# A change to a kernel

A Trainium2 kernel in raw Bass. Each change is traced through the code before it is run; then its result is given, and at the end why.

## The inputs

The reference program's inputs, by name, type and shape:

~~~text
x: float32 [4, 512, 256]
ctx_1024: float32 [4, 1601, 256]
L0_attn_Wq: float32 [256, 1024]
L0_attn_Wk: float32 [256, 1024]
L0_attn_Wv: float32 [256, 1024]
L0_attn_Wo: float32 [1024, 256]
L0_attn_bo: float32 [256]
L0_attn_rel_pos_bias: float32 [16, 256]
L0_xattn_Wq: float32 [256, 256]
L0_xattn_bq: float32 [256]
L0_xattn_Wkv: float32 [512, 256]
L0_xattn_bkv: float32 [512]
L0_xattn_q_gamma: float32 [16]
L0_xattn_k_gamma: float32 [16]
L0_ffn_classifier_weight: float32 [40, 256]
L0_ffn_e_score_correction_bias: float32 [40]
L0_ffn_gate_up_proj: float32 [40, 256, 256]
L0_ffn_down_proj: float32 [32, 256, 128]
~~~

## The kernel

This version passes the check below. Parts that the changes do not touch are left out, as marked.

~~~python
from contextlib import ExitStack
import concourse.bass as bass
from concourse import mybir
F32 = mybir.dt.float32
F32R = mybir.dt.float32r
I32 = mybir.dt.int32
ALU = mybir.AluOpType
ACT = mybir.ActivationFunctionType
AX = mybir.AxisListType
P = 128
B, T, D = 4, 512, 256
KD = D // P
TT = T // P
H = 16
# ... lines 15 to 19 left out
M_KEYS = 1601
XD = D // H
E_ROUTED, E_ALL, TOP_K, INTER = 32, 40, 6, 128
ROUTE_SCALE = 2.5
TILES = B * TT
# ... lines 25 to 27 left out
class Chain:
    def __init__(self, eng, sem):
        self.eng, self.sem, self.n = eng, sem, 0
    def then_wait(self, ins):
        self.n += 1
        ins.then_inc(self.sem, 1)
        self.eng.wait_ge(self.sem, self.n)
def rsqrt(dve, chain, out, x, tmp, done=None):
    chain.then_wait(dve.tensor_scalar(out.bitcast(I32), x.bitcast(I32), -0.5, float(RSQRT_MAGIC),
                                      ALU.mult, ALU.add))
    for step in range(3):
        chain.then_wait(dve.scalar_tensor_tensor(out=tmp, in0=out, scalar=-0.5, in1=out,
                                                 op0=ALU.mult, op1=ALU.mult))
        chain.then_wait(dve.tensor_tensor(tmp, tmp, x, ALU.mult))
# ... lines 42 to 45 left out
        else:
            chain.then_wait(last)
def layernorm(dve, chain, out, x, tiles, stats, mean_var, var, rstd, tmp, done=None):
    for t in range(tiles):
        last = dve.bn_stats(stats[:, t, :], x[:, t, :])
    chain.then_wait(last)
    for t in range(tiles):
        last = dve.bn_aggr(mean_var[:, t, :], stats[:, t, :])
    chain.then_wait(last)
    chain.then_wait(dve.tensor_scalar(var, mean_var[:, 0:tiles, 1], LN_EPS, None, ALU.add))
# ... lines 56 to 62 left out
def self_attention(nc, x, wq, wk, wv, wo, bo, bias_rev, ext_scratch, x1):
# ... lines 64 to 73 left out
    with ExitStack() as ctx:
        def sb(name, shape, dt=F32):
            return ctx.enter_context(nc.sbuf_tensor("sa_" + name, shape, dt))
# ... lines 77 to 79 left out
        def sem(name):
            sems.append(ctx.enter_context(nc.semaphore("sa_" + name)))
            return sems[-1]
# ... lines 83 to 89 left out
        xn = sb("xn", [P, TT, D])
# ... lines 91 to 93 left out
        q_hi = [[sb(f"q_hi{i}{a}", [P, T], F32R) for a in range(2)] for i in range(2)]
        q_lo = [[sb(f"q_lo{i}{a}", [P, T], F32R) for a in range(2)] for i in range(2)]
# ... lines 96 to 132 left out
        raw = [ot[:, 0:4, :], ot[:, 4:8, :], v_sb[:, 0:2, :]]
        raw = [r.rearrange("p a b -> p (a b)") for r in raw]
        with nc.Block() as block:
            @block.sync
            def _(sp):
                sp.dma_start(xn[:], x[0].rearrange("(t p) d -> p t d", p=P)).then_inc(x0_in, 16)
# ... lines 139 to 168 left out
            def _(act):
                for c in range(KD):
                    act.wait_ge(xt0_psum, c + 1)
                    act.activation(xt_hi[:, c, :], ptr[c][:], ACT.Copy).then_inc(xt0_hi_ready, 1)
# ... lines 173 to 242 left out
        with nc.Fori(0, B) as b:
            with nc.Block() as block:
# ... lines 245 to 253 left out
                def _(pool):
# ... lines 255 to 258 left out
                    for p in range(PAIRS):
# ... lines 260 to 263 left out
                        pool.tensor_copy(recip_wide[:, :, :].rearrange("p r (a d) -> p r a d", a=2),
                                         cols.rearrange("p (a r) -> p r a", a=2).unsqueeze(3)
                                         .to_broadcast([P, TT, 2, DH])).then_inc(recip_wide_ready, 1)
                @block.tensor
                def _(pe):
# ... lines 269 to 335 left out
                    for u in range(2 * TT):
                        t, half = divmod(u, 2)
# ... lines 338 to 370 left out
                def _(act):
# ... lines 372 to 379 left out
                    def part_k(p):
                        act.wait_ge(qk_psum, 2 * p + 2)
                        act.activation(k_hi[p % 2][:], pj[1][:], ACT.Copy).then_inc(qk_hi_ready, 1)
# ... lines 383 to 394 left out
                    for s in range(STEPS + PER_PAIR):
# ... lines 396 to 402 left out
                        if 0 <= t < STEPS and t % 2 == 1:
# ... lines 404 to 407 left out
                            act.activation(pt_blocks(h, r), turned(t), ACT.Copy).then_inc(pt_odd, 1)
                        if (s - LAG_OT) % PER_PAIR == PER_PAIR - 1 and s >= LAG_OT:
# ... lines 410 to 413 left out
                            act.activation(recip_bc[:], pr[:], ACT.Copy).then_inc(r_ready, 1)
                    for c in range(KD):
                        act.wait_ge(xt_psum, c + 1)
                        act.activation(xt_hi[:, c, :], ptr[c][:], ACT.Copy).then_inc(xt_hi_ready, 1)
                @block.vector
                def _(dve):
# ... lines 420 to 427 left out
                    def low_k(p):
                        dve.wait_ge(qk_hi_ready, 2 * p + 2)
                        dve.tensor_tensor(k_lo[p % 2][:], pj[1][:], k_hi[p % 2][:].bitcast(F32),
                                          ALU.subtract).then_inc(qk_lo_ready, 1)
# ... lines 432 to 446 left out
                    dve.wait_ge(toep_in, 16 * H // TOEP_HEADS)
                    for s in range(STEPS + PER_PAIR):
# ... lines 449 to 466 left out
                        if (s - LAG_OT) % PER_PAIR == PER_PAIR - 1 and s >= LAG_OT:
# ... lines 468 to 470 left out
                            dve.tensor_tensor(ot[:, p, :], po[:], recip_bc[:], ALU.mult
                                              ).then_inc(ot_ready, 1)
                    dve.wait_ge(x_next_in, 16)
                    layernorm(dve, chain, xn, xn, TT, stats, mean_var, var[:], rstd[:], tmp[:]
                              ).then_inc(xn_ready, 1)
                    dve.wait_ge(x_bo_ready, 1)
                    for t in range(TT):
                        if t == TT - 1:
                            for c in range(KD):
                                dve.wait_ge(xt_hi_ready, c + 1)
                                dve.tensor_tensor(xt_lo[:, c, :], ptr[c][:],
                                                  xt_hi[:, c, :].bitcast(F32), ALU.subtract)
                        dve.wait_ge(y_psum, t + 1)
                        dve.tensor_tensor(x_sb[:, t, :], y_banks[t][:, 0:D], x_sb[:, t, :], ALU.add
# ... lines 485 to 491 left out
def cross_attention(nc, x1, ctx_t, wq_t, bq, wkv_t, bkv, q_gamma, k_gamma, x2):
    SAFE = 40.0
    ROWS = 2 * XD
    QUADS = H // 4
    KT = -(-M_KEYS // P)
    GROUPS = [(0, 4), (4, 8), (8, 12), (12, KT)]
    KB_OF = [0, 1, 0, 2]
    SLOTS = QUADS * KT
    LAG_PV = 2
    RING = 6
    TURNED = 3
# ... lines 503 to 505 left out
    PLAN = [("kv", 0), ("kv", 1), ("kv", 2), ("kv", 3), ("o", 0), ("x", 0), ("x", 1), ("kv", 4),
            ("q", 0), ("q", 1), ("kv", 5), None, ("kv", 6), ("kt", 0), ("kt", 1), ("kv", 7),
            ("kt", 2), ("o", 0), ("kv", 8), ("kt", 3), ("kv", 9), ("kv", 10), ("kv", 11), ("kv", 12),
            ("qt", 0), ("qt", 1), ("qt", 2), ("qt", 3), ("kt", 4), ("kt", 5), ("o", 0), ("kt", 6),
            ("kt", 7), ("kt", 8), ("kt", 9), ("kt", 10), ("kt", 11), ("kt", 12), ("qt", 4), ("qt", 5),
            ("qt", 6), ("qt", 7), None, ("o", 0), None, None, None, None, None, None, None, None]
    RMS_AT = [4, 16, 23, 26]
    NORM_K_AT = [7, 8, 9, 10, 19, 20, 21, 22, 26, 27, 28, 29, 30]
    SPLIT_AFTER = 3
    CUTS = -(-KT // 2)
    CUT_AT = {4: 2, 6: 3, 12: 4, 17: 5, 21: 6}
    CUT_NEXT_AT = {31: 0, 33: 1}
    SQUARE_Q_AT = 10
# ... lines 519 to 521 left out
    CUT_Q_AT = [16, 29]
# ... lines 523 to 529 left out
    def rows_of(c):
        return min(P, M_KEYS - c * P)
    def quad(j):
        b, r = divmod(j, SLOTS)
        return b, r // KT, r % KT, rows_of(r % KT)
    def slots_of(b):
        return range(O_AT + 1) if b == B else range(SLOTS)
    def step_of(b, s):
        step = PLAN[s]
        if step is None or step[0] == "o" and not (b >= 0 and b * SLOTS + s > KT):
            return None
        if step[0] != "o" and b + 1 >= B:
            return None
        return step
    fill_at, bank_at, left_by, holder = {}, {}, {}, {}
    act_out, dve_out, prepared, before = {}, {}, {}, {}
    n_act = n_dve = 0
    for b in range(-1, B + 1):
        for s in slots_of(b):
            group = (b * SLOTS + s - LAG_PV) // KT
            if group >= 0 and (b * SLOTS + s - LAG_PV) % KT == 0:
                left_by[group] = holder.get(6 + group % 2)
            if step_of(b, s) is None:
                continue
            kind, i = step_of(b, s)
# ... lines 555 to 558 left out
            if kind in ("kt", "qt") or b < 0 and kind == "x":
# ... lines 560 to 565 left out
    def fill_of(batch, kind, i):
        return fill_at[batch - 1, PLAN.index((kind, i))]
    with ExitStack() as ctx:
        def sb(name, shape, dt=F32):
            return ctx.enter_context(nc.sbuf_tensor("xa_" + name, shape, dt))
        sems = []
        def sem(name):
            sems.append(ctx.enter_context(nc.semaphore("xa_" + name)))
            return sems[-1]
        ident = sb("ident", [P, P])
        ones = sb("ones", [P, P], F32R)
        wq_sb = sb("wq", [P, KD, D])
        wkv_hi = sb("wkv_hi", [P, KD, 2 * D], F32R)
        wkv_lo = sb("wkv_lo", [P, KD, 2 * D], F32R)
        bq_row = sb("bq", [P, D])
        bkv_row = sb("bkv", [P, 2 * D])
        gammas = sb("gammas", [P, 2, XD])
        gain = sb("gain", [P, XD])
        bound = sb("bound", [P, 1])
        unsafe = sb("unsafe", [P, 1], I32)
        x_sb = sb("x", [P, TT, D])
        xn = sb("xn", [P, TT, D])
        xt = sb("xt", [P, KD, T])
        qb = sb("qb", [P, 2, TT, D // 2])
# ... lines 590 to 596 stand in the diff
        k_aug = [sb(f"k_aug{i}", [P, QUADS, M_KEYS + 1], F32R) for i in range(2)]
        q_aug = [sb(f"q_aug{i}", [P, Q_RING, T], F32R) for i in range(2)]
        q_shift = sb("q_shift", [P, QUADS, T], F32R)
        v_one = [sb(f"v_one{i}", [P, KT, H, XD + 1]) for i in range(2)]
        probs = sb("probs", [P, RING, 2, T])
        maxima = sb("maxima", [P, H, TT, 2])
        o_sb = sb("o", [P, T])
        o_norm = sb("o_norm", [P, TT, 4, XD])
# ... lines 605 to 610 left out
        square_sum = [sb(f"square_sum{i}", [P, 4 * H]) for i in range(2)]
        rms = [sb(f"rms{i}", [P, 4 * H]) for i in range(4)]
        rms_q = sb("rms_q", [P, TT * H])
        rms_tmp = [sb(f"rms_tmp{i}", [P, 4 * H]) for i in range(2)]
        q_hi = xt[:].rearrange("p c t -> p (c t)").rearrange("p (t d) -> p t d", t=TT).bitcast(F32R)
        q_heads = qb[:].rearrange("p a t (h d) -> p (a t h) d", d=XD)
        wkv_raw = x_sb[:].rearrange("p t d -> p (t d)").rearrange("p (c n) -> p c n", c=KD)
        banks = ctx.enter_context(nc.psum_tensor("xa_banks", [P, 8, 512], F32))
        wkv_in = sem("wkv_in")
        w_in = sem("w_in")
        ctx_in = [sem("ctx_in0"), sem("ctx_in1")]
# ... lines 622 to 627 left out
        wkv_ready = sem("wkv_ready")
        ct0_hi_done = sem("ct0_hi_done")
        ct_ready = sem("ct_ready")
        xn_ready = sem("xn_ready")
        prep_psum = sem("prep_psum")
        prep_out = sem("prep_out")
        prep_out_act = sem("prep_out_act")
# ... lines 635 to 640 stand in the diff
        q_tok_ready = sem("q_tok_ready")
        max_psum = sem("max_psum")
        max_ready = sem("max_ready")
        shift_zeroed = sem("shift_zeroed")
        shift_tok_ready = sem("shift_tok_ready")
        shift_psum = sem("shift_psum")
        shift_ready = sem("shift_ready")
        s_psum = sem("s_psum")
        probs_ready = sem("probs_ready")
        pv_done = sem("pv_done")
        o_ready = sem("o_ready")
        x_bv_ready = sem("x_bv_ready")
# ... lines 653 to 658 stand in the diff
            if act_out[f]:
                eng.wait_ge(prep_out_act, act_out[f])
            if dve_out[f]:
                eng.wait_ge(prep_out, dve_out[f])
        with nc.Block() as block:
            @block.sync
            def _(sp):
                def load(batch, g):
                    i, lo, n = (CUTS * batch + g) % 2, 2 * g * P, cut_size(g)
                    if CUTS * batch + g >= 2:
                        sp.wait_ge(ct_ready, CUTS * batch + g - 1)
                    sp.dma_start(raw[i][:, :, 0:n], ctx_t[batch].rearrange("(c p) m -> p c m", p=P)
                                 [:, :, lo:lo + n]).then_inc(ctx_in[i], 16)
# ... lines 672 to 676 left out
                load_x(xn, 0, x_norm_in)
# ... lines 678 to 687 left out
                for b in range(-1, B + 1):
                    nb = b + 1
                    for s in slots_of(b):
                        if nb < B and s in LOAD_AT:
                            load(nb, LOAD_AT[s])
# ... lines 693 to 699 left out
                        if nb + 1 < B and s == LOAD_X_AT:
                            sp.wait_ge(q_ready, nb + 1)
                            load_x(xn, nb + 1, x_norm_in)
                        if nb + 1 < B and s in LOAD_NEXT_AT:
                            load(nb + 1, LOAD_NEXT_AT[s])
                sp.wait_ge(x2_out, 16 * B)
            @block.gpsimd
            def _(pool):
                chain = Chain(pool, pool_chain)
                def cut(batch, g):
                    i, n, count = (CUTS * batch + g) % 2, cut_size(g), CUTS * batch + g
                    pool.wait_ge(ctx_in[i], 16 * (count // 2 + 1))
                    before_b, before_g = divmod(count - 2, CUTS)
                    pool.wait_ge(prep_psum, fill_of(before_b, "kv", min(2 * before_g + 1, KT - 1)) + 1)
                    chain.then_wait(pool.tensor_copy(ct_hi[i][:, :, 0:n], raw[i][:, :, 0:n]))
                    pool.tensor_tensor(ct_lo[i][:, :, 0:n], raw[i][:, :, 0:n],
                                       ct_hi[i][:, :, 0:n].bitcast(F32), ALU.subtract
                                       ).then_inc(ct_ready, 1)
# ... lines 718 to 734 stand in the diff
                    if c >= TURNED:
                        pool.wait_ge(prep_psum, fill_of(batch, "kt", c - TURNED) + 1)
                    elif batch >= 1:
                        pool.wait_ge(prep_psum, fill_of(batch - 1, "kt", KT + c - TURNED) + 1)
                    heads = kb[KB_OF[g]][0:m, i, :].rearrange("p (h d) -> p h d", h=H)
                    chain.then_wait(pool.tensor_copy(k_tok[slot][0:m, :, 0:XD], heads))
                    pool.tensor_tensor(k_tok[slot][0:m, :, XD:ROWS], heads,
                                       k_tok[slot][0:m, :, 0:XD].bitcast(F32), ALU.subtract
                                       ).then_inc(k_tok_ready, 1)
                def cut_q(batch, half):
                    if half == 0:
                        pool.wait_ge(q_ready, batch + 1)
                    else:
                        pool.wait_ge(prep_psum, fill_of(batch, "qt", 3) + 1)
                    n = TT * H // 2
                    twice = (q_heads[:, half * n:(half + 1) * n, :].unsqueeze(2)
                             .to_broadcast([P, n, 2, XD]))
                    hi, lo = (q.rearrange("p t (h a d) -> p (t h) a d", a=2, d=XD)
                              for q in (q_hi, q_lo[:]))
                    chain.then_wait(pool.tensor_copy(hi, twice))
                    pool.tensor_tensor(lo, twice, hi.bitcast(F32), ALU.subtract
                                       ).then_inc(q_tok_ready, 1)
                chain.then_wait(pool.memset(ident[:], 0.0))
                chain.then_wait(pool.memset(sq[:, 0, 0:P], 0.0))
# ... lines 759 to 762 left out
                for j in range(4):
                    chain.then_wait(pool.memset(sq[ROWS * j:ROWS * j + 1, 0, 0:P], 1.0))
                pool.tensor_copy(ones[:], sq[:, 0, 0:P]).then_inc(const_ready, 1)
                for v in v_one:
                    last = pool.memset(v[:, :, :, XD:XD + 1], 1.0)
                last.then_inc(const_ready, 1)
                for b in range(-1, B + 1):
                    nb = b + 1
                    for s in slots_of(b):
                        step = step_of(b, s)
                        if step is not None and step[0] == "o":
                            g = (b * SLOTS + s) // KT - 1
                            if g % QUADS == 0:
                                pool.wait_ge(x_bv_ready, g // QUADS + 1)
                            wait_out(pool, fill_at[b, s])
                            cols = x_sb[:, :, (g % QUADS) * 4 * XD:(g % QUADS + 1) * 4 * XD]
                            pool.tensor_tensor(cols, cols, o_norm[:].rearrange("p t j d -> p t (j d)"),
                                               ALU.add).then_inc(x2_part, 1)
                        if 0 <= b < B and s == STORE_AT:
                            pool.wait_ge(x_in, 16 * (b + 1))
                            pool.tensor_tensor(x_sb[:], x_sb[:],
                                               bkv_row[:, D:2 * D].unsqueeze(1).to_broadcast([P, TT, D]),
# ... lines 785 to 794 stand in the diff
                            cut(nb, CUT_AT[s])
                        if s == SQUARE_Q_AT:
                            wait_out(pool, fill_of(nb, "q", 1))
                            pool.tensor_tensor(xn[:].rearrange("p t (h d) -> p (t h) d", d=XD),
# ... lines 799 to 806 stand in the diff
                    m, count, i = rows_of(c), CUTS * batch + c // 2, c % 2
                    pe.wait_ge(ct_ready, count + 1)
                    n = 0
                    for k in range(KD):
                        for u, w in ((ct_hi, wkv_hi), (ct_hi, wkv_lo), (ct_lo, wkv_hi)):
                            last = pe.matmul(banks[0:m, bank, :], u[count % 2][:, k, i * P:i * P + m],
                                             w[:, k, :], start=(n == 0), stop=(n == 3 * KD - 1))
                            n += 1
                    return last
                def turn_k(batch, c, bank):
                    m = rows_of(c)
                    pe.wait_ge(k_tok_ready, batch * KT + c + 1)
                    for g in range(QUADS):
                        last = pe.transpose(banks[:, bank, g * P:g * P + m],
                                            k_tok[(batch * KT + c) % TURNED][0:m, 4 * g:4 * g + 4, :]
# ... lines 822 to 824 left out
                def turn_x(batch, c, bank):
                    pe.wait_ge(xn_ready, batch + 1)
                    for t in range(TT):
                        last = pe.transpose(banks[:, bank, t * P:(t + 1) * P],
                                            xn[:, t, c * P:(c + 1) * P], ident[:])
                    return last
                def project_q(batch, half, bank):
                    wait_out(pe, fill_of(batch, "x", 1))
                    if batch == 0:
                        pe.wait_ge(w_in, 80)
                    for i in range(2):
                        t = 2 * half + i
                        for c in range(KD):
                            last = pe.matmul(banks[:, bank, i * D:(i + 1) * D],
# ... lines 839 to 841 left out
                def turn_q(batch, n, bank):
                    half, g, part = n // 4, n // 2 % 2, (q_hi, q_lo)[n % 2]
                    pe.wait_ge(q_tok_ready, 2 * batch + half + 1)
                    for t in range(TT):
                        last = pe.transpose(banks[:, bank, t * P:(t + 1) * P],
                                            part[:, t, g * P:(g + 1) * P].bitcast(F32), ident[:])
# ... lines 848 to 853 left out
                def prepare(b, s):
                    step = step_of(b, s)
                    if step is None:
                        return
                    kind, i = step
                    f = fill_at[b, s]
                    if before[f] is not None:
                        wait_out(pe, before[f])
                    group = (b * SLOTS + s - LAG_PV) // KT
                    if group >= 1:
                        pe.wait_ge(o_ready, group)
                    if kind == "kv":
                        last = keys_values(b + 1, i, bank_at[f])
                    elif kind == "kt":
# ... lines 868 to 872 left out
                    elif kind == "qt":
                        last = turn_q(b + 1, i, bank_at[f])
                    else:
                        last = turn_heads((b * SLOTS + s) // KT - 1, bank_at[f])
                    last.then_inc(prep_psum, 1)
                def scores(j, shifted):
# ... lines 879 to 885 left out
                    for k, q in enumerate(parts):
                        for i in range(4):
                            rows = slice(ROWS * i, ROWS * (i + 1))
# ... lines 889 to 894 left out
                def times_v(j):
                    b, g, c, m = quad(j)
                    group = j // KT
                    pe.wait_ge(probs_ready, 2 * j + 2)
                    if c == 0:
                        if group >= 2:
                            pe.wait_ge(o_ready, group - 1)
                        if left_by[group] is not None:
                            wait_out(pe, left_by[group])
                    for i in range(4):
                        last = pe.matmul(banks[32 * i:32 * i + XD + 1, 6 + group % 2, :],
                                         v_one[b % 2][0:m, c, 4 * g + i, :],
                                         probs[0:m, (2 * j + i // 2) % RING, i % 2, :],
                                         start=(c == 0), stop=(c == KT - 1))
                    last.then_inc(pv_done, 1)
                def largest(b):
                    if b >= 1:
                        pe.wait_ge(probs_ready, 2 * SLOTS * b)
                    for n in range(2 * H * TT):
                        h, t, half = n // (2 * TT), n // 2 % TT, n % 2
                        count = 2 * H * TT * b + n
                        if count >= 2:
                            pe.wait_ge(max_ready, count - 1)
                        rows = slice(ROWS * (h % 4), ROWS * (h % 4 + 1))
                        for i in range(2):
                            at = SPAN_AT[2 * half + i]
# ... lines 921 to 926 left out
                    for t in range(TT):
# ... lines 928 to 930 left out
                        for g in range(QUADS):
                            last = pe.transpose(banks[:, 4 + t % 2, g * P:(g + 1) * P],
                                                k_tok[t % 2][:, 4 * g:4 * g + 4, :]
# ... lines 934 to 936 left out
                def run(b, shifted):
                    for s in slots_of(b):
                        j = b * SLOTS + s
                        if 0 <= b < B:
                            scores(j, shifted)
                        if 0 <= j - LAG_PV < B * SLOTS:
# ... lines 943 to 958 left out
            def _(act):
                act.wait_ge(wkv_in, 16)
                act.activation(wkv_hi[:], wkv_raw, ACT.Copy).then_inc(wkv_hi_done, 1)
                for g in range(2):
                    act.wait_ge(ctx_in[g], 16)
                    act.activation(ct_hi[g][:], raw[g][:], ACT.Copy).then_inc(ct0_hi_done, 1)
                def evacuate(b, s):
                    step = step_of(b, s)
                    if step is None or not (step[0] in ("kt", "qt") or b < 0 and step[0] == "x"):
                        return
                    kind, i = step
                    nb, f = b + 1, fill_at[b, s]
                    act.wait_ge(prep_psum, f + 1)
                    if kind == "kt":
                        m = rows_of(i)
                        act.activation(k_aug[nb % 2][:, :, i * P:i * P + m],
                                       banks[:, bank_at[f], :].rearrange("p (g k) -> p g k", g=QUADS)
                                       [:, :, 0:m], ACT.Copy).then_inc(prep_out_act, 1)
                    elif kind == "x":
                        act.activation(xt[:, i, :], banks[:, bank_at[f], :], ACT.Copy
                                       ).then_inc(prep_out_act, 1)
# ... lines 980 to 987 stand in the diff
                            if n >= RING:
                                act.wait_ge(pv_done, (n - RING) // 2 + 1)
                            act.activation(probs[0:m, n % RING, :, :],
                                           banks[0:m, 2 * (n % 3):2 * (n % 3) + 2, :], ACT.Exp
                                           ).then_inc(probs_ready, 1)
                        evacuate(b, s)
            @block.vector
            def _(dve):
                chain = Chain(dve, dve_chain)
                def newton(out, x, tmp, done=None):
                    chain.then_wait(dve.scalar_tensor_tensor(out=tmp, in0=out, scalar=-0.5, in1=out,
                                                             op0=ALU.mult, op1=ALU.mult))
                    chain.then_wait(dve.tensor_tensor(tmp, tmp, x, ALU.mult))
                    last = dve.scalar_tensor_tensor(out=out, in0=tmp, scalar=1.5, in1=out,
                                                    op0=ALU.add, op1=ALU.mult)
                    if done is not None:
                        last.then_inc(done, 1)
                    else:
                        chain.then_wait(last)
                def rms_part(part, squares, total, out, tmp, done):
                    if part == 0:
                        chain.then_wait(dve.tensor_reduce(total, squares, AX.X, ALU.add))
                        chain.then_wait(dve.tensor_scalar(total, total, 1.0 / XD, RMS_EPS,
                                                          ALU.mult, ALU.add))
                    elif part == 1:
                        chain.then_wait(dve.tensor_scalar(out.bitcast(I32), total.bitcast(I32), -0.5,
                                                          float(RSQRT_MAGIC), ALU.mult, ALU.add))
                        newton(out, total, tmp)
                    else:
                        newton(out, total, tmp)
                        newton(out, total, tmp, done)
                def rms_k(batch, g, part):
                    lo, hi = GROUPS[g]
                    m, n = rows_of(lo), (hi - lo) * H
                    if part == 0:
# ... lines 1023 to 1029 stand in the diff
                    step = step_of(b, s)
                    if step is None or step[0] in ("kt", "qt") or b < 0 and step[0] == "x":
                        return
                    kind, i = step
                    nb, f = b + 1, fill_at[b, s]
                    bank = bank_at[f]
                    if kind == "kv":
                        m, g = rows_of(i), i // 4
                        if i % 4 == 0 and g == 2:
                            dve.wait_ge(k_tok_ready, nb * KT + GROUPS[0][1])
                        elif i % 4 == 0 and nb >= 1:
                            dve.wait_ge(k_tok_ready, (nb - 1) * KT + GROUPS[g + 2 if g == 0 else g][1])
                        dve.wait_ge(prep_psum, f + 1)
                        dve.tensor_tensor(kb[KB_OF[g]][0:m, i % 4, :], banks[0:m, bank, 0:D],
                                          bkv_row[0:m, 0:D], ALU.add).then_inc(k_out, 1)
                        dve.tensor_copy(v_one[nb % 2][0:m, i, :, 0:XD],
                                        banks[0:m, bank, D:2 * D].rearrange("p (h d) -> p h d", h=H)
                                        ).then_inc(prep_out, 1)
                        return
                    dve.wait_ge(prep_psum, f + 1)
                    if kind == "kt":
                        m = rows_of(i)
                        dve.tensor_copy(k_aug[nb % 2][:, :, i * P:i * P + m],
# ... lines 1053 to 1056 left out
                    elif kind == "q":
                        dve.tensor_tensor(qb[:, :, 2 * i:2 * i + 2, :],
                                          banks[:, bank, :].rearrange("p (t a d) -> p a t d", t=2, a=2),
                                          bq_row[:].rearrange("p (a d) -> p a d", a=2).unsqueeze(2)
                                          .to_broadcast([P, 2, 2, D // 2]), ALU.add
                                          ).then_inc(prep_out, 1)
                    elif kind == "qt":
                        dve.tensor_copy(q_aug[i % 2][:, (4 * nb + i // 2) % Q_RING, :], banks[:, bank, :]
                                        ).then_inc(prep_out, 1)
                    else:
                        group = (b * SLOTS + s) // KT - 1
                        heads = banks[:, bank, :].rearrange("p (t j d) -> p t j d", t=TT, j=4)
                        chain.then_wait(dve.reciprocal(rec[:], heads[:, :, :, XD:XD + 1]
# ... lines 1070 to 1072 left out
                        dve.tensor_tensor(o_norm[:], heads[:, :, :, 0:XD],
                                          rec[:].unsqueeze(3).to_broadcast([P, TT, 4, XD]), ALU.mult
                                          ).then_inc(prep_out, 1)
                def normalise_x(batch):
                    dve.wait_ge(x_norm_in, 16 * (batch + 1))
                    layernorm(dve, chain, xn, xn, TT, stats, mean_var, var[:], rstd[:], tmp[:]
                              ).then_inc(xn_ready, 1)
                def shift(b):
                    for n in range(2 * H * TT):
                        h, t, half = n // (2 * TT), n // 2 % TT, n % 2
                        dve.wait_ge(max_psum, 2 * H * TT * b + n + 1)
                        dve.tensor_reduce(maxima[:, h, t, half:half + 1],
                                          banks[:, 2 * (n % 2):2 * (n % 2) + 2, 0:SPAN],
                                          AX.XY, ALU.max).then_inc(max_ready, 1)
                    dve.wait_ge(max_ready, 2 * H * TT * (b + 1))
                    for t in range(TT):
                        dve.memset(k_tok[t % 2][:].bitcast(F32), 0.0).then_inc(shift_zeroed, 1)
                        dve.wait_ge(shift_zeroed, TT * b + t + 1)
                        dve.tensor_reduce(k_tok[t % 2][:, :, 0:1], maxima[:, :, t, :], AX.X, ALU.max,
                                          negate=True).then_inc(shift_tok_ready, 1)
                        dve.wait_ge(shift_psum, TT * b + t + 1)
# ... lines 1094 to 1099 stand in the diff
                for g in range(2):
                    dve.wait_ge(ct0_hi_done, g + 1)
                    dve.tensor_tensor(ct_lo[g][:], raw[g][:], ct_hi[g][:].bitcast(F32),
                                      ALU.subtract).then_inc(ct_ready, 1)
                    if g == 0:
                        normalise_x(0)
                dve.wait_ge(w_in, 80)
                chain.then_wait(dve.tensor_tensor(gain[:], gammas[:, 0, :], gammas[:, 1, :], ALU.mult))
                chain.then_wait(dve.tensor_reduce(bound[:], gain[:], AX.X, ALU.max,
                                                  apply_absolute_value=True))
                dve.tensor_scalar(unsafe[:], bound[:], SAFE / 4.0, None, ALU.is_gt)
                dve.tensor_scalar(gain[:], gain[:], float(XD) ** -0.5, None, ALU.mult
                                  ).then_inc(gain_done, 1)
                dve.wait_ge(gain_done, 1)
                risk = dve.value_load(unsafe[0:1, 0:1], min_val=0, max_val=1)
                for b in range(-1, B + 1):
                    nb = b + 1
                    if 0 <= b < B:
                        with dve.If(risk > 0):
                            shift(b)
                        with dve.Else():
# ... lines 1121 to 1126 stand in the diff
                            dve.wait_ge(pv_done, j + 1)
                            dve.tensor_copy(o_sb[:], banks[:, 6 + group % 2, :]
                                            ).then_inc(o_ready, 1)
                        if nb >= B:
                            continue
                        for g, at in enumerate(RMS_AT):
                            if 0 <= s - at < 3:
                                rms_k(nb, g, s - at)
                        if 0 <= s - RMS_Q_AT < 3:
                            if s == RMS_Q_AT:
                                dve.wait_ge(q_sq_ready, nb + 1)
                            rms_part(s - RMS_Q_AT, xn[:].rearrange("p t (h d) -> p (t h) d", h=H),
                                     square_sum[1][:], rms_q[:], rms_tmp[1][:], None)
                        if s == NORM_Q_AT:
                            chain.then_wait(dve.tensor_tensor(
                                q_heads, q_heads, rms_q[:].unsqueeze(2).to_broadcast([P, TT * H, XD]),
                                ALU.mult))
                        if s == GAIN_Q_AT:
                            dve.tensor_tensor(q_heads, q_heads, gain[:].unsqueeze(1)
                                              .to_broadcast([P, TT * H, XD]), ALU.mult
                                              ).then_inc(q_ready, 1)
                        if s == NORM_X_AT and nb + 1 < B:
                            normalise_x(nb + 1)
        nc.all_engine_barrier(sems_to_clear=range(sems[0].num, sems[-1].num + 1))
def experts(nc, x2, cls_t, score_bias, gate_up_t, down_t, out):
# ... lines 1152 to 1156 left out
    with ExitStack() as ctx:
        def sb(name, shape, dt=F32):
            return ctx.enter_context(nc.sbuf_tensor("mo_" + name, shape, dt))
        sems = []
        def sem(name):
            sems.append(ctx.enter_context(nc.semaphore("mo_" + name)))
            return sems[-1]
        ident = sb("ident", [P, P])
        acc = sb("acc", [P, TILES, D])
        xn = sb("xn", [P, TILES, D])
# ... lines 1167 to 1185 left out
        dn_raw = [sb(f"dn_raw{i}", [P, D]) for i in range(2)]
        gu_hi = [sb(f"gu_hi{i}", [P, KD, 2 * INTER], F32R) for i in range(2)]
        gu_lo = [sb(f"gu_lo{i}", [P, KD, 2 * INTER], F32R) for i in range(2)]
        dn_hi = [sb(f"dn_hi{i}", [P, D], F32R) for i in range(2)]
        dn_lo = [sb(f"dn_lo{i}", [P, D], F32R) for i in range(2)]
# ... lines 1191 to 1194 left out
        banks = ctx.enter_context(nc.psum_tensor("mo_banks", [P, 8, 512], F32))
# ... lines 1196 to 1223 left out
        with nc.Block() as block:
# ... lines 1225 to 1249 left out
            def _(pool):
# ... lines 1251 to 1255 left out
                def low(done, i):
                    pool.wait_ge(w_hi_ready, done + 1)
                    pool.tensor_tensor(gu_lo[i][:], gu_raw[i][:], gu_hi[i][:].bitcast(F32), ALU.subtract)
                    pool.tensor_tensor(dn_lo[i][:], dn_raw[i][:], dn_hi[i][:].bitcast(F32), ALU.subtract
# ... lines 1260 to 1266 left out
            def _(pe):
                pe.wait_ge(ident_ready, 1)
                for n in range(KD * B):
                    c, g = n % KD, n // KD
                    pe.wait_ge(xn_ready, g + 1)
                    for t in range(TT):
                        last = pe.transpose(banks[:, n, t * P:(t + 1) * P],
                                            xn[:, TT * g + t, c * P:(c + 1) * P], ident[:])
# ... lines 1275 to 1332 left out
            def _(act):
                act.wait_ge(router_in, 32)
                act.activation(cls_hi[:], cls[:], ACT.Copy).then_inc(cls_ready, 1)
# ... lines 1336 to 1346 left out
                def front(turn, j):
# ... lines 1348 to 1351 left out
                    act.activation(h_hi[j % 2][:], hidden[j % 2][:], ACT.Copy).then_inc(h_hi_ready, 1)
                def cut(turn, i):
                    act.wait_ge(gu_in[i], turn * 32 + 32)
                    act.activation(gu_hi[i][:], gu_raw[i][:], ACT.Copy)
                    act.activation(dn_hi[i][:], dn_raw[i][:], ACT.Copy).then_inc(w_hi_ready, 1)
                def step(turn, j, last=False):
# ... lines 1358 to 1373 left out
            def _(dve):
# ... lines 1375 to 1393 left out
                chain.then_wait(last)
# ... lines 1395 to 1400 left out
                chain.then_wait(dve.tensor_reduce(var[:], scores[:], AX.X, ALU.add))
                chain.then_wait(dve.reciprocal(rstd[:], var[:]))
                chain.then_wait(dve.tensor_tensor(scores[:], scores[:],
                                                  rstd[:].unsqueeze(2).to_broadcast([P, TILES, E_ALL]),
                                                  ALU.mult))
                chain.then_wait(dve.tensor_tensor(choice[:, :, 0:E_ALL], scores[:],
# ... lines 1407 to 1410 left out
                chain.then_wait(last)
                for t in range(TILES):
                    last = dve.match_replace(left[:, t, :], top[:, t, :], choice[:, t, :], -HUGE)
                chain.then_wait(last)
                chain.then_wait(dve.tensor_tensor(left[:, :, 0:E_ALL], left[:, :, 0:E_ALL],
                                                  choice[:, :, 0:E_ALL], ALU.not_equal))
                chain.then_wait(dve.scalar_tensor_tensor(
                    out=weights[:].rearrange("p e t -> p t e"), in0=left[:, :, 0:E_ALL],
                    scalar=ROUTE_SCALE, in1=scores[:], op0=ALU.mult, op1=ALU.mult))
                chain.then_wait(dve.tensor_reduce(
# ... lines 1421 to 1426 left out
                def front(turn, j):
# ... lines 1428 to 1432 left out
                    dve.tensor_tensor(hidden[j % 2][:], banks[:, 2 * (j % 2) + 1, :], silu[j % 2][:],
                                      ALU.mult).then_inc(h_ready, 1)
                    dve.wait_ge(h_hi_ready, turn * PER_TURN + (j + 1))
                    dve.tensor_tensor(h_lo[j % 2][:], hidden[j % 2][:], h_hi[j % 2][:].bitcast(F32),
                                      ALU.subtract).then_inc(h_lo_ready, 1)
# ... lines 1438 to 1502 left out
~~~

## The check

Each version is built for the chip and then run in the instruction-level simulator with its race detector on. The run must end, and the outputs must be finite and agree with the reference within bounds. A version can fail by a data race, a semaphore race, a deadlock, NaN or inf, wrong values, a read of memory that it has not written, or a refusal by the build. The simulator fills memory that was never written with NaN and refuses most reads of bytes that still belong to an earlier tile. The race detector takes semaphore waits and drains, with what follows from them, as order. Queue order serves between TensorE's matmuls and transposes, except in the row-tile case below; on another engine it does not order a compute instruction's write after an earlier compute instruction's read, whatever the distance. It also counts as data races, when nothing orders them, two engines on one PSUM bank and 32-partition quadrant, reads included; two matmuls from different row tiles of one tiling mode into one bank and quadrant; and two Pool instructions in which different Q7 cores both read or both write the same 16 partitions, the cores being counted from each operand's start partition. A wait on an engine's compute instruction covers its earlier compute instructions. Most reads of SBUF or PSUM bytes last written under another tensor's name are refused, padding included.

## Change 1, to the kernel above

~~~diff
--- before.py
+++ after.py
@@ -590,7 +590,7 @@
         q_lo = sb("q_lo", [P, TT, D], F32R)
         k_tok = [sb(f"k_tok{i}", [P, H, ROWS], F32R) for i in range(TURNED)]
         kb = [sb(f"kb{i}", [P, n, D]) for i, n in enumerate((4, 4, 1))]
-        sq = sb("sq", [P, 4, D])
+        sq = sb("sq", [P, 5, D])
         raw = [sb(f"raw{i}", [P, KD, 2 * P]) for i in range(2)]
         ct_hi = [sb(f"ct_hi{i}", [P, KD, 2 * P], F32R) for i in range(2)]
         ct_lo = [sb(f"ct_lo{i}", [P, KD, 2 * P], F32R) for i in range(2)]
@@ -635,6 +635,9 @@
         k_out = sem("k_out")
         sq_ready = sem("sq_ready")
         rms_ready = sem("rms_ready")
+        kn_ready = sem("kn_ready")
+        k0_hi_done = sem("k0_hi_done")
+        q0_hi_done = sem("q0_hi_done")
         k_tok_ready = sem("k_tok_ready")
         q_sq_ready = sem("q_sq_ready")
         q_ready = sem("q_ready")
@@ -653,6 +656,8 @@
         x2_part = sem("x2_part")
         dve_chain = sem("dve_chain")
         pool_chain = sem("pool_chain")
+        def sq_at(c):
+            return 4 if c == KT - 1 else c % 4
         def cut_size(g):
             return min(M_KEYS - 2 * g * P, 2 * P)
         def wait_out(eng, f):
@@ -718,17 +723,17 @@
                 def square_k(batch, c):
                     m, g, i = rows_of(c), c // 4, c % 4
                     pool.wait_ge(k_out, batch * KT + c + 1)
-                    if i == 0 and batch * 4 + g >= 1:
+                    if i == 0 and c < KT - 1 and batch * 4 + g >= 1:
                         pool.wait_ge(rms_ready, batch * 4 + g)
-                    pool.tensor_tensor(sq[0:m, i, :], kb[KB_OF[g]][0:m, i, :], kb[KB_OF[g]][0:m, i, :],
+                    pool.tensor_tensor(sq[0:m, sq_at(c), :], kb[KB_OF[g]][0:m, i, :], kb[KB_OF[g]][0:m, i, :],
                                        ALU.mult).then_inc(sq_ready, 1)
                 def norm_k(batch, c):
                     m, g, i = rows_of(c), c // 4, c % 4
                     pool.wait_ge(rms_ready, batch * 4 + g + 1)
                     heads = kb[KB_OF[g]][0:m, i, :].rearrange("p (h d) -> p h d", h=H)
-                    chain.then_wait(pool.tensor_tensor(
-                        heads, heads, rms[g][0:m, i * H:(i + 1) * H].unsqueeze(2)
-                        .to_broadcast([m, H, XD]), ALU.mult))
+                    pool.tensor_tensor(heads, heads, rms[g][0:m, i * H:(i + 1) * H].unsqueeze(2)
+                                       .to_broadcast([m, H, XD]), ALU.mult).then_inc(kn_ready, 1)
+                    pool.wait_ge(kn_ready, batch * KT + c + 1)
                 def split_k(batch, c):
                     m, g, i = rows_of(c), c // 4, c % 4
                     slot = (batch * KT + c) % TURNED
@@ -785,10 +790,14 @@
                                                ALU.add).then_inc(x_bv_ready, 1)
                         if nb >= B:
                             continue
-                        if step is not None and step[0] == "kv":
+                        if nb >= 1 and step is not None and step[0] == "kv":
                             square_k(nb, step[1])
                         if s in NORM_K_AT:
                             norm_k(nb, NORM_K_AT.index(s))
+                        if s in CUT_NEXT_AT and nb + 1 < B:
+                            cut(nb + 1, CUT_NEXT_AT[s])
+                        if nb == 0:
+                            continue
                         if s + SPLIT_AFTER < SLOTS and (PLAN[s + SPLIT_AFTER] or ("", 0))[0] == "kt":
                             split_k(nb, PLAN[s + SPLIT_AFTER][1])
                         if s in CUT_AT:
@@ -799,8 +808,6 @@
                                                q_heads, q_heads, ALU.mult).then_inc(q_sq_ready, 1)
                         if s in CUT_Q_AT:
                             cut_q(nb, CUT_Q_AT.index(s))
-                        if s in CUT_NEXT_AT and nb + 1 < B:
-                            cut(nb + 1, CUT_NEXT_AT[s])
             @block.tensor
             def _(pe):
                 def keys_values(batch, c, bank):
@@ -980,8 +987,49 @@
                     else:
                         act.activation(q_aug[i % 2][:, (4 * nb + i // 2) % Q_RING, :],
                                        banks[:, bank_at[f], :], ACT.Copy).then_inc(prep_out_act, 1)
+                def high_first(s):
+                    step = step_of(-1, s)
+                    if step is not None and step[0] == "kv":
+                        c = step[1]
+                        m, g, i = rows_of(c), c // 4, c % 4
+                        act.wait_ge(k_out, c + 1)
+                        if i == 0 and 1 <= g < 3:
+                            act.wait_ge(rms_ready, g)
+                        act.activation(sq[0:m, sq_at(c), :], kb[KB_OF[g]][0:m, i, :], ACT.Square
+                                       ).then_inc(sq_ready, 1)
+                    if s + SPLIT_AFTER < SLOTS and (PLAN[s + SPLIT_AFTER] or ("", 0))[0] == "kt":
+                        c = PLAN[s + SPLIT_AFTER][1]
+                        m, g, i = rows_of(c), c // 4, c % 4
+                        act.wait_ge(kn_ready, c + 1)
+                        if c >= TURNED:
+                            act.wait_ge(prep_psum, fill_of(0, "kt", c - TURNED) + 1)
+                        act.activation(k_tok[c % TURNED][0:m, :, 0:XD],
+                                       kb[KB_OF[g]][0:m, i, :].rearrange("p (h d) -> p h d", h=H), ACT.Copy
+                                       ).then_inc(k0_hi_done, 1)
+                    if s in CUT_AT:
+                        g = CUT_AT[s]
+                        n = cut_size(g)
+                        act.wait_ge(ctx_in[g % 2], 16 * (g // 2 + 1))
+                        act.wait_ge(prep_psum, fill_of(0, "kv", 2 * g - 3) + 1)
+                        act.activation(ct_hi[g % 2][:, :, 0:n], raw[g % 2][:, :, 0:n], ACT.Copy
+                                       ).then_inc(ct0_hi_done, 1)
+                    if s == SQUARE_Q_AT:
+                        wait_out(act, fill_of(0, "q", 1))
+                        act.activation(xn[:].rearrange("p t (h d) -> p (t h) d", d=XD), q_heads, ACT.Square
+                                       ).then_inc(q_sq_ready, 1)
+                    if s in CUT_Q_AT:
+                        half, n = CUT_Q_AT.index(s), TT * H // 2
+                        if half == 0:
+                            act.wait_ge(q_ready, 1)
+                        else:
+                            act.wait_ge(prep_psum, fill_of(0, "qt", 3) + 1)
+                        act.activation(q_hi.rearrange("p t (h a d) -> p (t h) a d", a=2, d=XD),
+                                       q_heads[:, half * n:(half + 1) * n, :].unsqueeze(2)
+                                       .to_broadcast([P, n, 2, XD]), ACT.Copy).then_inc(q0_hi_done, 1)
                 for b in range(-1, B):
                     for s in slots_of(b):
+                        if b < 0:
+                            high_first(s)
                         for n in range(2 * (b * SLOTS + s), 2 * (b * SLOTS + s) + 2) if b >= 0 else ():
                             _, _, _, m = quad(n // 2)
                             act.wait_ge(s_psum, n + 1)
@@ -1023,7 +1071,7 @@
                         dve.wait_ge(sq_ready, batch * KT + hi)
                     if part == 1 and batch >= 1:
                         dve.wait_ge(k_tok_ready, (batch - 1) * KT + hi)
-                    rms_part(part, sq[0:m, 0:hi - lo, :].rearrange("p t (h d) -> p (t h) d", h=H),
+                    rms_part(part, sq[0:m, sq_at(lo):sq_at(lo) + hi - lo, :].rearrange("p t (h d) -> p (t h) d", h=H),
                              square_sum[0][0:m, 0:n], rms[g][0:m, 0:n], rms_tmp[0][0:m, 0:n],
                              rms_ready)
                 def evacuate(b, s):
@@ -1094,6 +1142,30 @@
                         dve.tensor_copy(q_shift[:, :, t * P:(t + 1) * P],
                                         banks[:, 4 + t % 2, :].rearrange("p (g k) -> p g k", g=QUADS)
                                         ).then_inc(shift_ready, 1)
+                def low_first(s):
+                    if s + SPLIT_AFTER < SLOTS and (PLAN[s + SPLIT_AFTER] or ("", 0))[0] == "kt":
+                        c = PLAN[s + SPLIT_AFTER][1]
+                        m, g, i = rows_of(c), c // 4, c % 4
+                        dve.wait_ge(k0_hi_done, c + 1)
+                        dve.tensor_tensor(k_tok[c % TURNED][0:m, :, XD:ROWS],
+                                          kb[KB_OF[g]][0:m, i, :].rearrange("p (h d) -> p h d", h=H),
+                                          k_tok[c % TURNED][0:m, :, 0:XD].bitcast(F32), ALU.subtract
+                                          ).then_inc(k_tok_ready, 1)
+                    if s in CUT_AT:
+                        g = CUT_AT[s]
+                        n = cut_size(g)
+                        dve.wait_ge(ct0_hi_done, g + 1)
+                        dve.tensor_tensor(ct_lo[g % 2][:, :, 0:n], raw[g % 2][:, :, 0:n],
+                                          ct_hi[g % 2][:, :, 0:n].bitcast(F32), ALU.subtract
+                                          ).then_inc(ct_ready, 1)
+                    if s in CUT_Q_AT:
+                        half, n = CUT_Q_AT.index(s), TT * H // 2
+                        dve.wait_ge(q0_hi_done, half + 1)
+                        hi, lo = (q.rearrange("p t (h a d) -> p (t h) a d", a=2, d=XD)
+                                  for q in (q_hi, q_lo[:]))
+                        dve.tensor_tensor(lo, q_heads[:, half * n:(half + 1) * n, :].unsqueeze(2)
+                                          .to_broadcast([P, n, 2, XD]), hi.bitcast(F32), ALU.subtract
+                                          ).then_inc(q_tok_ready, 1)
                 dve.wait_ge(wkv_hi_done, 1)
                 dve.tensor_tensor(wkv_lo[:], wkv_raw, wkv_hi[:].bitcast(F32), ALU.subtract
                                   ).then_inc(wkv_ready, 1)
@@ -1121,6 +1193,8 @@
                             dve.nop()
                     for s in slots_of(b):
                         evacuate(b, s)
+                        if b < 0:
+                            low_first(s)
                         j = b * SLOTS + s - LAG_PV
                         if j >= 0 and j % KT == KT - 1:
                             group = j // KT
~~~

### Trace

1. Hunks in order.
 - `sq` grows from 4 to 5 rows of D.
 - New semaphores are `kn_ready`, `k0_hi_done`, `q0_hi_done`.
 - `sq_at(12)` is 4, otherwise `c % 4`.
 - `square_k` uses `sq_at` and drops its rms wait for c=12.
 - `norm_k` counts on `kn_ready` instead of `chain`.
 - Pool skips squares, splits, cuts and the q work for nb=0, and `cut(nb + 1, ..)` moves ahead of the split.
 - ACT gains `high_first(s)`, before `evacuate`.
 - `rms_k` reads through `sq_at(lo)`.
 - DVE gains `low_first(s)`, after `evacuate`.

2. Space. Printed tensors with `sq` at 5120 bytes: constants and weights up to `gain` 14528; `x_sb`, `xn`, `xt`, `qb`, `q_lo` 20480; `k_tok` 6144; `kb` 9216; `sq` 5120; `raw`/`ct` 12288; `k_aug` 51264; `q_shift` 8192; `v_one` 28288; `probs` 24576; `maxima`, `o`, `o_norm` 3584; sums and rms 2304. The `rms_tmp` pair is counted there. Extended total: 187696 at most. `q_aug` costs 4096 per Q_RING, whose value is left out. At 6 the total is 212272, near the limit of about 208 KiB. Recount: 14528+20480+6144+9216+5120+12288+51264+8192+28288+24576+3584+2304 = 185984, so the 187696 above is wrong. At 6 it is 210560, leaving about 2,200 for a few small tensors (`stats`, `rec` and the like). At 7 even the old version (213632) would not have fitted. The build looks safe.

3. PLAN positions: kv0..3 at 0..3, x at 5,6, kv4 at 7, q at 8,9, kv5 10, kv6 12, kt0 13, kt1 14, kv7 15, kt2 16, kv8 18, kt3 19, kv9..12 at 20..23, qt0..3 at 24..27, kt4,5 at 28,29, kt6..12 at 31..37. Splits fall at s=10,11,13,16,25,26,28..34.

4. ACT's first `sq` write at s=0: is it ordered after Pool's `tensor_copy(ones[:], sq[:, 0, 0:P])`? Pool's old square of the same bytes had only `pool.wait_ge(k_out, 1)` in front, with no wait on Pool's own copy in the printed lines. Queue order does not cover write-after-read on Pool, so in the passing version `k_out` ≥ 1 had to carry that order (PE's const wait is left out). ACT waits for the same `k_out` value, so the same edge covers it.

5. Row reuse of `sq`. c=4 at s=7 waits `rms_ready` 1, which DVE gives at s=6. c=8 at s=18 waits 2, given by DVE at s=18 part 2. `low_first(18)` is empty and kv8's evacuation wait, `k_tok_ready` 4, was met at s=16, so no cycle. c=12 at s=23 uses the fresh row 4, and group 3 reads `sq[0:65, 4:5, :]`. For batch 1, c=0 waits `rms_ready` 4, which covers row 4 as well.

6. Context cuts. ACT for g=2..6 waits kv 1,3,5,7,9, equal to the old `2 * before_g + 1`. `ctx_in[g % 2]` needs 16*(g//2+1), as before. DVE waits `ct0_hi_done` g+1, which also carries PE's release of `ct_lo`. `raw` is reloaded only after `ct_ready`, which DVE raises after both reads. First: s=4, ct0_hi_done 3, ct_ready 3. Last: s=21, n=65, ct_ready 7.

7. Can Pool's 8th `ct_ready` increment stand in for DVE's 7th? Pool reaches `cut(1,0)` at s=31 after `norm_k(0,12)` at s=30, which waited `rms_ready` 4 from DVE s=28. A wait covers DVE's earlier instructions, s=21 included. No mixing.

8. The same question for `sq_ready`, `k_tok_ready`, `q_sq_ready`, `q_tok_ready`. Pool's batch-1 square waits `rms_ready` 4, after `sq_ready` 13. Its splits follow waits on `rms_ready` 5, and `cut_q` waits `q_ready` 2, both later on DVE than every batch-0 increment. Its q square follows batch 1's q evacuation. The increments are ordered.

9. K splits. ACT waits `kn_ready` c+1, and for c≥3 also kt(c-3). Trips: s=10 c=0, with the norm at 7; s=16 c=3 needs kt0 at 13; s=31 c=9 needs kt6 at 31 before ACT evacuates 31. Does PE need that evacuation first? kt6 needs `k_tok_ready` 7 (s=28) and the release of earlier fills only. s=34 c=12 needs kt9, with `k_tok_ready` 10 from s=31, and `kn_ready` 13 from Pool s=30, fed by `rms_ready` 4 at DVE s=28. It proceeds. DVE's low half waits `k0_hi_done`, so PE, `kb` and `rms` reuse through `k_tok_ready` cover ACT and Pool too.

10. Q path. ACT squares into `xn` after `wait_out(act, fill_of(0, "q", 1))`, so both `xn` transposes are done. DVE's normalising write of `q_heads` follows `q_sq_ready`. Half 0 at s=16 overwrites `xt` after `q_ready` 1. Half 1 at s=29 waits qt3 at 27, and PE had waited for DVE's `q_tok_ready`, so DVE's reads of `q_hi` are over. Later writers of `xt` and `qb` follow PE's qt4, which waits `q_tok_ready` 2.

11. Could s=16 hang? DVE waits `q0_hi_done` 1 in `low_first(16)`. ACT waits `q_ready` 1, which DVE raises at GAIN_Q_AT, later in the same iteration body. If GAIN_Q_AT is at most 15 it is already raised; at 16 or above it is a cycle. That value is left out. Square at 10, three rms parts, norm and gain fit in 11..15 ahead of the cut at 16, but this stays open.

12. Moved `cut(nb + 1)`: at s=31 it waits kv11 (s=22) and a load whose own `ct_ready` need is cut 5 (s=17); at s=33, cut 6 (s=21). LOAD_NEXT_AT is left out. The printed dependencies do not need the split at 31 or 33.

13. Operands. ACT's views have partition plus at most three free dimensions, in SBUF from partition 0, fp32 into fp32 or F32R. Square appears in every table set among the cheap functions, according to the Trainium skill's notes on ScalarE precision budgets and filler; precisely, it is listed with identity and relu at a 1-ULP budget. The build places any needed load. No new PSUM access arises.

14. Weighing: no data or semaphore race follows from the printed lines. The riskiest new access is ACT's write of `sq` and `k_tok`, closed by `act.wait_ge(rms_ready, g)` and `act.wait_ge(prep_psum, fill_of(0, "kt", c - TURNED) + 1)`. The residual risk is the hang of step 11. The forecast is a pass.

Verdict before the run: it passes the check (chance of passing: 80 in 100).

### Result

The version passed the check. It also gave the right result on a Trainium2 chip.

## Why change 1 passed

A near version deadlocked:

~~~text
DeadlockException: Deadlock detected!
simulate(): machine quiescent with 28 timeline(s) still parked — deadlock:
  core 0 I-14603: parked on SemWait { wait: SyncWait { sync_type: semaphore, id: 161, ant_name: Some("xa_rms_ready"), wait_mode: sem_ge_imm, wait_value: Some(3), wait_reg: None }, receive_overhead_ns: 8 }
  core 0 I-16251: parked on SemWait { wait: SyncWait { sync_type: semaphore, id: 163, ant_name: Some("xa_k0_hi_done"), wait_mode: sem_ge_imm, wait_value: Some(5), wait_reg: None }, receive_overhead_ns: 7 }
[cut]
~~~

From that version to this one (the hunks that bear on the fault; one other is left out):

~~~diff
--- before.py
+++ after.py
@@ -591,5 +591,5 @@
         k_tok = [sb(f"k_tok{i}", [P, H, ROWS], F32R) for i in range(TURNED)]
         kb = [sb(f"kb{i}", [P, n, D]) for i, n in enumerate((4, 4, 1))]
-        sq = sb("sq", [P, 4, D])
+        sq = sb("sq", [P, 5, D])
         raw = [sb(f"raw{i}", [P, KD, 2 * P]) for i in range(2)]
         ct_hi = [sb(f"ct_hi{i}", [P, KD, 2 * P], F32R) for i in range(2)]
@@ -657,4 +657,6 @@
         dve_chain = sem("dve_chain")
         pool_chain = sem("pool_chain")
+        def sq_at(c):
+            return 4 if c == KT - 1 else c % 4
         def cut_size(g):
             return min(M_KEYS - 2 * g * P, 2 * P)
@@ -992,7 +994,7 @@
                         m, g, i = rows_of(c), c // 4, c % 4
                         act.wait_ge(k_out, c + 1)
-                        if i == 0 and g >= 1:
+                        if i == 0 and 1 <= g < 3:
                             act.wait_ge(rms_ready, g)
-                        act.activation(sq[0:m, i, :], kb[KB_OF[g]][0:m, i, :], ACT.Square
+                        act.activation(sq[0:m, sq_at(c), :], kb[KB_OF[g]][0:m, i, :], ACT.Square
                                        ).then_inc(sq_ready, 1)
                     if s + SPLIT_AFTER < SLOTS and (PLAN[s + SPLIT_AFTER] or ("", 0))[0] == "kt":
@@ -1070,5 +1072,5 @@
                     if part == 1 and batch >= 1:
                         dve.wait_ge(k_tok_ready, (batch - 1) * KT + hi)
-                    rms_part(part, sq[0:m, 0:hi - lo, :].rearrange("p t (h d) -> p (t h) d", h=H),
+                    rms_part(part, sq[0:m, sq_at(lo):sq_at(lo) + hi - lo, :].rearrange("p t (h d) -> p (t h) d", h=H),
                              square_sum[0][0:m, 0:n], rms[g][0:m, 0:n], rms_tmp[0][0:m, 0:n],
                              rms_ready)
~~~

The likeliest break was a cycle between ACT and DVE during the first preparation, `b = -1`, where each now waits for the other; here the cycle spans s=23 and s=25.

In the near version ACT, at s=23 with `("kv", 12)`, had i=0 and g=3, so `if i == 0 and g >= 1` made it wait for `rms_ready` 3. DVE raises that in part 2 of group 2, at s=25 (`RMS_AT` 23). But DVE calls `low_first(25)` before the rms parts, and there it waits for `k0_hi_done` 5. ACT raises that only in its own s=25, behind the blocked s=23. The message shows both parked waits, `xa_rms_ready` Some(3) and `xa_k0_hi_done` Some(5).

The passing version gives c=12 its own row, `return 4 if c == KT - 1 else c % 4`, in `sq` of `[P, 5, D]`, so it no longer has to wait for group 2's rows to be read. `if i == 0 and 1 <= g < 3` drops the wait, and `sq_at(lo)` makes group 3 read row 4. The next batch's overwrite of row 4 stays ordered by the `rms_ready` 4 wait at its c=0.

The deciding rule comes from the code: a wait must not need an increment that the other engine issues behind its own wait for one that this engine issues only behind the first wait.

The trace in hindsight. The forecast was right. Step 5 came nearest: "c=12 at s=23 uses the fresh row 4". It did not show that a wait there would have closed a cycle through s=25; step 9 ran s=10, 16, 31 and 34, and step 14 named lines that prevent races.

Step 2: "187696 at most" and "the total is 212272" are false; the sums are 185984 and 210560, as its own recount found. Its conclusion did not need the value of `Q_RING`, since the old version's fit bounds it at 6, but it rested on the sizes of the left-out tensors.

Step 13: "Square appears in every table set" is not what the notes say; the named fillers are relu, copy, identity and abs, and Square is only listed at 1 ULP.

Steps 4, 11 and 12 rested on left-out lines. The pass settles that the tensors fit and that neither `GAIN_Q_AT` nor `LOAD_NEXT_AT` causes a hang.

To carry over. When work on one in-order engine is split between two that wait on each other inside a step loop, check for every buffer-reuse wait at which step, and behind which wait of the other engine, its increment is issued. Test the steps where a reuse wait looks ahead of its producer, not only the first and last.
